# A change to a kernel

A Trainium2 kernel in raw Bass. Each change is traced through the code before it is run; then its result is given, and at the end why.

## The inputs

The reference program's inputs, by name, type and shape:

~~~text
L0_attn_x: float32 [2, 1024, 256]
L0_attn_Wqkv: float32 [256, 768]
L0_attn_Wproj: float32 [256, 256]
L0_attn_lambda_q1: float32 [8]
L0_attn_lambda_k1: float32 [8]
L0_attn_lambda_q2: float32 [8]
L0_attn_lambda_k2: float32 [8]
L0_ffn_w_router: float32 [256]
L0_ffn_wq: float32 [256, 2048]
L0_ffn_bq: float32 [2048]
L0_ffn_wk: float32 [256, 1024]
L0_ffn_bk: float32 [1024]
L0_ffn_wv: float32 [256, 1024]
L0_ffn_bv: float32 [1024]
L0_ffn_wo: float32 [2048, 256]
L0_ffn_w_gate: float32 [256, 1024]
L0_ffn_w_up: float32 [256, 1024]
L0_ffn_w_down: float32 [1024, 256]
L0_ffn_ln1_w: float32 [256]
L0_ffn_ln2_w: float32 [256]
L1_attn_memory: float32 [256, 128]
L1_attn_Wq: float32 [1024, 256]
L1_attn_Wk: float32 [1024, 128]
L1_attn_Wv: float32 [1024, 128]
L1_attn_Wo: float32 [256, 1024]
L1_attn_log_beta: float32 [8]
L1_attn_g_state: float32 [256]
L1_attn_b_state: float32 [256]
L1_attn_g_mem: float32 [128]
L1_attn_b_mem: float32 [128]
L1_ffn_W_fc: float32 [1024, 256]
L1_ffn_W_proj: float32 [256, 1024]
~~~

## The kernel

This version passes the check below. Parts that the changes do not touch are left out, as marked.

~~~python
from contextlib import ExitStack
import numpy as np
import concourse.bass as bass
from concourse import mybir
F32 = mybir.dt.float32
BF16 = mybir.dt.bfloat16
ALU = mybir.AluOpType
ACT = mybir.ActivationFunctionType
AX = mybir.AxisListType
ds = bass.ds
P = 128
B, T, D = 2, 1024, 256
# ... lines 13 to 58 left out
class Count:
    def __init__(self, eng, sem):
        self.eng, self.sem, self.n, self.base = eng, sem, 0, 0
    def step(self, ins):
        ins.then_inc(self.sem, 1)
        self.n += 1
        return ins
    def join(self):
        self.eng.wait_ge(self.sem, self.base + self.n)
    def link(self, ins):
        self.step(ins)
        self.join()
def attention_inputs(nc, K, w_qkv_in, x_in, lam_in):
    X, ident, qk_parts, VA = K.X, K.ident, K.qk_parts, K.VA
    with ExitStack() as ctx:
# ... lines 74 to 114 left out
        def _(pool):
# ... lines 116 to 120 left out
            c.join()
# ... lines 122 to 127 left out
            c.join()
            c.step(pool.memset(VA[:, :, :, VD0:VD0 + 1], 1.0))
            c.join()
# ... lines 131 to 144 left out
            c.join()
        @block.vector
        def _(dve):
# ... lines 148 to 159 left out
            c.join()
            dve.tensor_reduce(lam_s[:, 0:2], lam_t[:], AX.X, ALU.add).then_inc(s_lame, 1)
            dve.wait_ge(s_lame, 2)
            c.link(dve.tensor_tensor(lam_s[:, 0:1], lam_s[:, 3:4], lam_s[:, 2:3], ALU.subtract))
# ... lines 164 to 166 left out
            def normal(g):
                dve.wait_ge(s_turned, g)
                for k in range(GT):
                    dve.tensor_scalar(xn[:, k, :], X[:, ds(g * GT + k, 1), :], mv[:, ds(g * GT + k, 1), 0],
                                      rstd[:, ds(g * GT + k, 1)], ALU.subtract, ALU.mult).then_inc(s_xn, 1)
            def in_order(g, last=False):
                dve.wait_ge(s_parts, 16 * g)
                for j in range(4):
                    dve.wait_ge(s_hi, 4 * g + j + 1)
                    dve.tensor_tensor(rest[:, j, :], qk_ps[:, j, :], parts[:, j, 0, :], ALU.subtract).then_inc(s_rest, 1)
# ... lines 177 to 181 left out
                for j in range(4):
                    dve.wait_ge(s_mid, 4 * g + j + 1)
                    dve.tensor_tensor(parts[:, j, 2, :], rest[:, j, :], parts[:, j, 1, :], ALU.subtract).then_inc(s_lo, 1)
# ... lines 185 to 231 left out
def attention_heads(nc, K):
# ... lines 233 to 237 left out
    with ExitStack() as ctx:
# ... lines 239 to 352 left out
        def _(dve):
# ... lines 354 to 367 left out
            def split(h):
# ... lines 369 to 375 left out
                dve.tensor_tensor(mrest[:, 1, :], m, msplit[:, 0, :], ALU.subtract).then_inc(s_mdve, 1)
# ... lines 377 to 379 left out
                dve.tensor_tensor(mrest[:, 2, :], mrest[:, 1, :], msplit[:, 1, :], ALU.subtract).then_inc(s_mdve, 1)
                done(4)
                dve.tensor_copy(msplit[:, 2, :], mrest[:, 2, :]).then_inc(s_msp, 1)
            def outputs(h):
                dve.wait_ge(s_ons, h.count(2, 2))
                dve.wait_ge(s_tn, h.count(1, 1))
                dve.reciprocal(rec[:], ONS[:, :, :, VD0]).then_inc(s_rec, 1)
# ... lines 387 to 449 left out
        def _(pe):
# ... lines 451 to 470 left out
            def maxima(h):
# ... lines 472 to 474 left out
                for u in range(FIRST, NU):
                    unit_scores(first, u)
                    yield
                for u in range(FIRST):
# ... lines 479 to 483 left out
                    yield
# ... lines 485 to 554 left out
def add_normalised(nc, ctx, K, name, semaphore):
# ... lines 556 to 560 left out
    class Tail:
        added = s_add
        scaled = s_ys
        def vector(self, dve, y_ps, g, between=None):
# ... lines 565 to 573 left out
            for k in range(GT):
                dve.tensor_scalar(ys[:, k, :], y_ps[:, k, :], mv[:, k, 0:1], rstd[:, k:k + 1], ALU.subtract,
# ... lines 576 to 677 left out
def route(nc, K, w):
    HS, ET, SEL = K.HS, K.ET, K.SEL
    with ExitStack() as ctx:
# ... lines 681 to 691 left out
        before = sb("b0_before", [P, P])
# ... lines 693 to 716 left out
        def _(pool):
# ... lines 718 to 722 left out
            c.join()
# ... lines 724 to 727 left out
            c.join()
# ... lines 729 to 733 left out
        def _(dve):
# ... lines 735 to 741 left out
            with dve.Fori(0, NT) as t:
                dve.tensor_scalar(HS[:, ds(t, 1), :], K.X[:, ds(t, 1), :], mv[:, ds(t, 1), 0], rstd[:, ds(t, 1)],
                                  ALU.subtract, ALU.mult).then_inc(s_hs, 1)
# ... lines 745 to 758 left out
            for t in range(NT):
                b, i = divmod(t, TB)
# ... lines 761 to 835 left out
def routed_ffn(nc, K):
    XS, ROPE = K.XS, K.ROPE
    NQ = H1 + KV1
    with ExitStack() as ctx:
# ... lines 840 to 903 left out
        def _(dve):
# ... lines 905 to 912 left out
            for n in range(4):
                b, c = divmod(n, 2)
# ... lines 915 to 920 left out
            def reciprocals(g):
                hh = slice(2 * g, 2 * g + 2)
                dve.wait_ge(s_ex, 4 * g + 4)
                dve.reciprocal(rden[:, hh, :], den[:, hh, :]).then_inc(s_rd, 1)
# ... lines 925 to 944 left out
            for u in range(FF1 // P):
# ... lines 946 to 948 left out
                c.link(dve.reciprocal(e2[:, u % 2, :], e2[:, u % 2, :]))
# ... lines 950 to 953 left out
            c.link(dve.reciprocal(gg[:], gs1[:]))
# ... lines 955 to 959 left out
            c.join()
# ... lines 961 to 993 left out
        def _(pe):
# ... lines 995 to 1010 left out
            for n in range(4):
                b, c = divmod(n, 2)
# ... lines 1013 to 1055 left out
                    values(g - 1)
            turn(H1 // 2 - 1)
            values(H1 // 2 - 1)
            pe.wait_ge(s_oc, H1 // 2)
            for b in range(B):
                for hd in range(H1):
                    ins = pe.matmul(y_ps[:, b, :], aT[:, hd, b * P:(b + 1) * P], K.w_o[:, hd, :], start=(hd == 0),
                                    stop=(hd == H1 - 1))
            ins.then_inc(s_y, 1)
            turn_h(pe, 1)
            pe.wait_ge(s_hT, 2)
            for u in range(FF1 // P):
                if u >= 4:
                    pe.wait_ge(s_m, u - 3)
                for W, c0 in ((K.w_gate, 0), (K.w_up, S)):
                    for m in range(KC):
                        ins = pe.matmul(big[:, u % 4, c0:c0 + S], W[:, m, u * P:(u + 1) * P], hT[:, m, :],
                                        start=(m == 0), stop=(m == KC - 1))
                ins.then_inc(s_gu, 1)
            for b in range(B):
                for u in range(FF1 // P):
                    if b == 0:
                        pe.wait_ge(s_m, u + 1)
                    ins = pe.matmul(y_ps[:, b, :], mT[:, u, b * P:(b + 1) * P], K.w_down[:, u, :], start=(u == 0),
                                    stop=(u == FF1 // P - 1))
            ins.then_inc(s_y, 1)
def routed_output(nc, K):
    with ExitStack() as ctx:
        sem = Semaphores(nc, ctx)
        y_ps = ctx.enter_context(nc.psum_tensor("b2_y", [P, 2, GT, D], F32))
        out = ctx.enter_context(nc.sbuf_tensor("b2_out", [P, GT, D], F32))
        s_y, s_o = sem("b2_y_"), sem("b2_o_")
        tail = add_normalised(nc, ctx, K, "b2t", sem)
        ctx.callback(sem.clear)
        block = ctx.enter_context(nc.Block())
        @block.tensor
        def _(pe):
            for g in range(NG):
                if g >= 2:
                    pe.wait_ge(s_o, GT * (g - 1))
                for k in range(GT):
                    t = g * GT + k
                    ins = pe.matmul(y_ps[:, g % 2, k, :], K.ET[:, t, :], K.GX[:, t // TB, :], start=True, stop=True)
                ins.then_inc(s_y, 1)
        @block.vector
        def _(dve):
            for g in range(NG):
                dve.wait_ge(s_y, g + 1)
                dve.wait_ge(tail.scaled, GT * g)
                for k in range(GT):
                    t = g * GT + k
                    dve.scalar_tensor_tensor(out=out[:, k, :], in0=K.HS[:, t, :], scalar=K.NSEL[:, t:t + 1],
                                             in1=y_ps[:, g % 2, k, :], op0=ALU.mult, op1=ALU.add).then_inc(s_o, 1)
                dve.wait_ge(s_o, GT * g + GT)
                tail.vector(dve, out, g)
        @block.gpsimd
        def _(pool):
            for g in range(NG):
                tail.gpsimd(pool, g)
def load_routed(sp, K, w, s):
    n = 0
    kp = lambda a: a.rearrange("(c p) n -> p c n", p=P)
    row = lambda a, n_: a.rearrange("(a n) -> a n", a=1).broadcast_to([P, n_])
    for dst, src in ((K.w_router[:], row(w["w_router"], D)), (K.ln1[:], row(w["ln1_w"], D)), (K.ln2[:], row(w["ln2_w"], D)),
                     (K.b_v[:], row(w["bv"], KV1 * HD1)), (K.rope_tab[:], kp(w["rope"])),
                     (K.w_q[:], kp(w["wq"])), (K.w_k[:], kp(w["wk"])), (K.w_v[:], kp(w["wv"])), (K.w_o[:], kp(w["wo"])),
                     (K.w_gate[:], kp(w["w_gate"])), (K.w_up[:], kp(w["w_up"])), (K.w_down[:], kp(w["w_down"]))):
        sp.dma_start(dst, src).then_inc(s, 16)
        n += 16
    return n
def alloc_routed(nc, ctx, K):
    sb = lambda n, s, d=F32: ctx.enter_context(nc.sbuf_tensor(n, s, d))
    K.w_q, K.w_k, K.w_v = sb("w_q", [P, KC, H1 * HD1]), sb("w_k", [P, KC, KV1 * HD1]), sb("w_v", [P, KC, KV1 * HD1])
    K.w_o = sb("w_o", [P, H1 * HD1 // P, D])
    K.w_gate, K.w_up, K.w_down = sb("w_gate", [P, KC, FF1]), sb("w_up", [P, KC, FF1]), sb("w_down", [P, FF1 // P, D])
    K.w_router, K.ln1, K.ln2, K.b_v = sb("w_router", [P, D]), sb("ln1", [P, D]), sb("ln2", [P, D]), sb("b_v", [P, KV1 * HD1])
    K.rope_tab = sb("rope_tab", [P, TB, 2 * HD1])
    K.b_qk, K.b_qk_sw = sb("b_qk", [P, H1 + KV1]), sb("b_qk_sw", [P, H1 + KV1])
    K.HS, K.ET = sb("HS", [P, NT, D]), sb("ET", [P, NT, P])
    K.SCORE, K.SEL, K.NSEL = sb("SCORE", [P, NT]), sb("SEL", [P, NT]), sb("NSEL", [P, NT])
# ... lines 1136 to 1143 stand in the diff
    with ExitStack() as ctx:
        sb = lambda n, s, d=F32: ctx.enter_context(nc.sbuf_tensor("c0_" + n, s, d))
        sem = Semaphores(nc, ctx, "c0_")
        mem, WkT, WvT, WoT, Wq = K.memory, K.WkT, K.WvT, K.WoT, K.Wq
        stats, mv, rstd, mn, mnT = (sb("stats", [P, MC, 6]), sb("mv", [P, MC, 2]), sb("rstd", [P, MC]),
                                    sb("mn", [P, MC, MD]), sb("mnT", [P, NMEM]))
        g_mem, b_mem, beta = K.g_mem, K.b_mem, K.beta
        KT, VT = sb("KT", [P, 2, NMEM]), sb("VT", [P, 2, NMEM])
        tstats, tmv, trs, tvar = sb("tstats", [P, NT, 6]), sb("tmv", [P, NT, 2]), sb("trs", [P, NT]), sb("tvar", [P, NT])
        mT_ps = ctx.enter_context(nc.psum_tensor("c0_mT", [P, 512], F32))
        kv_ps = ctx.enter_context(nc.psum_tensor("c0_kv", [P, 2, 512], F32))
        pr_ps = ctx.enter_context(nc.psum_tensor("c0_pr", [P, 3, 512], F32))
        s_ld = K.s_mem
        s_st, s_pool, s_rs, s_mn, s_T, s_mT, s_kv, s_kvc, s_pr, s_prc, s_beta, s_trs, s_t = (
            sem(n) for n in "st pool rs mn T mT kv kvc pr prc beta trs t".split())
        ctx.callback(sem.clear)
        block = ctx.enter_context(nc.Block())
        @block.sync
        def _(sp):
            load_memory(sp, K, w)
            load_ffn(sp, K, K.w_ffn)
        @block.gpsimd
        def _(pool):
            c = Count(pool, s_pool)
            pool.wait_ge(s_st, 2 * MC)
            c.link(pool.tensor_scalar(rstd[:], mv[:, :, 1], LN_EPS, None, ALU.add))
            pool.tensor_tensor(rstd[:], rstd[:], K.mhalf[:, 0:MC], ALU.pow).then_inc(s_rs, 1)
            pool.wait_ge(s_t, 2 * NT)
            c.link(pool.tensor_scalar(trs[:], tmv[:, :, 1], LN_EPS, None, ALU.add))
            c.link(pool.tensor_tensor(trs[:], trs[:], K.mhalf[:], ALU.pow))
            c.link(pool.tensor_tensor(tvar[:], tmv[:, :, 1], trs[:], ALU.mult))
            c.link(pool.tensor_tensor(tvar[:], tvar[:], trs[:], ALU.mult))
            c.link(pool.tensor_scalar(tvar[:], tvar[:], LN_EPS, None, ALU.add))
            c.link(pool.tensor_tensor(tvar[:], tvar[:], K.mhalf[:], ALU.pow))
            c.link(pool.tensor_tensor(K.x_rstd[:], trs[:], tvar[:], ALU.mult))
        @block.vector
        def _(dve):
            for t in range(NT):
                dve.bn_stats(tstats[:, t, :], K.X[:, t, :]).then_inc(s_t, 1)
            dve.wait_ge(s_t, NT)
            for t in range(NT):
                dve.bn_aggr(tmv[:, t, :], tstats[:, t, :]).then_inc(s_t, 1)
            dve.wait_ge(s_ld, 16 * K.MEM_LOADS)
            for k in range(MC):
                dve.bn_stats(stats[:, k, :], mem[:, k, :]).then_inc(s_st, 1)
            dve.wait_ge(s_st, MC)
            for k in range(MC):
                dve.bn_aggr(mv[:, k, :], stats[:, k, :]).then_inc(s_st, 1)
            dve.wait_ge(s_rs, 1)
            for k in range(MC):
                dve.tensor_scalar(mn[:, k, :], mem[:, k, :], mv[:, k, 0:1], rstd[:, k:k + 1], ALU.subtract,
                                  ALU.mult).then_inc(s_mn, 1)
            dve.wait_ge(s_beta, 1)
            dve.tensor_scalar(beta[:], beta[:], 0.5, None, ALU.mult).then_inc(s_beta, 1)
            dve.wait_ge(s_T, 1)
            dve.tensor_scalar(mnT[:], mT_ps[:, 0:NMEM], g_mem[:, 0:1], b_mem[:, 0:1], ALU.mult, ALU.add).then_inc(s_mT, 1)
            dve.wait_ge(s_t, 2 * NT)
            dve.tensor_copy(K.x_mean[:], tmv[:, :, 0])
            for h in range(H2):
                for n, dst in ((0, K.M), (2, K.VO)):
                    dve.wait_ge(s_pr, 3 * h + n + 1)
                    dve.tensor_copy(dst[:, :, h, :], pr_ps[:, n, :].rearrange("p (m n) -> p m n", m=2)).then_inc(s_prc, 1)
        @block.scalar
        def _(act):
            act.wait_ge(s_ld, 16 * K.MEM_LOADS)
            act.activation(beta[:], beta[:], ACT.Exp).then_inc(s_beta, 1)
            act.wait_ge(s_beta, 2)
            for h in range(H2):
                act.wait_ge(s_kv, h + 1)
                if h >= 2:
                    act.wait_ge(s_pr, 3 * h - 3)
                act.activation(KT[:, h % 2, :], kv_ps[:, h % 2, 0:NMEM], ACT.Identity, scale=beta[:, h:h + 1]).then_inc(s_kvc, 1)
                act.activation(VT[:, h % 2, :], kv_ps[:, h % 2, NMEM:2 * NMEM], ACT.Copy).then_inc(s_kvc, 1)
                act.wait_ge(s_pr, 3 * h + 2)
                act.activation(K.G[:, :, h, :], pr_ps[:, 1, :].rearrange("p (m n) -> p m n", m=2), ACT.Copy).then_inc(s_mT, 1)
        @block.tensor
        def _(pe):
            pe.wait_ge(s_mn, MC)
            for k in range(MC):
                ins = pe.transpose(mT_ps[:, k * P:(k + 1) * P], mn[:, k, :], K.ident[:])
            ins.then_inc(s_T, 1)
            pe.wait_ge(s_mT, 1)
            def keys_values(h):
                if h >= 2:
                    pe.wait_ge(s_kvc, 2 * (h - 1))
                pe.matmul(kv_ps[:, h % 2, 0:NMEM], WkT[:, h * HD2:(h + 1) * HD2], mnT[:], start=True, stop=True)
                pe.matmul(kv_ps[:, h % 2, NMEM:2 * NMEM], WvT[:, h * HD2:(h + 1) * HD2], mnT[:], start=True,
                          stop=True).then_inc(s_kv, 1)
            keys_values(0)
            for h in range(H2):
                if h + 1 < H2:
                    keys_values(h + 1)
                pe.wait_ge(s_kvc, 2 * h + 2)
                KTh, VTh = KT[:, h % 2, :], VT[:, h % 2, :]
                pe.wait_ge(s_prc, 2 * h)
                pe.wait_ge(s_mT, h + 1)
                for n, (L, R) in enumerate(((Wq[:, h, :], KTh), (VTh, KTh), (VTh, WoT[:, h, :]))):
                    for m in range(2):
# ... lines 1242 to 1252 stand in the diff
        sb = lambda n, s, d=F32: ctx.enter_context(nc.sbuf_tensor("c1_" + n, s, d))
        sem = Semaphores(nc, ctx, "c1_")
        sems = lambda n: [sem(f"{n}{c}") for c in range(CHAINS)]
        xs, hT = sb("xs", [P, CHAINS, D]), sb("hT", [P, CHAINS, KC, P])
        R, wT = sb("R", [P, CHAINS, H2, NMEM]), sb("wT", [P, CHAINS, H2, MC, P])
        x8, nd, nd2 = (sb(n, [P, CHAINS, H2, 8]) for n in ("x8", "nd", "nd2"))
        stat, mm = sb("stat", [P, CHAINS, H2, 6]), sb("mm", [P, CHAINS, H2, 2])
        S1, S2, u, v, q, l, nt = (sb(n, [P, CHAINS, H2]) for n in ("S1", "S2", "u", "v", "q", "l", "negtau"))
        ystat, ymv, yr, ys = sb("ystat", [P, CHAINS, 6]), sb("ymv", [P, CHAINS, 2]), sb("yr", [P, CHAINS]), sb("ys", [P, CHAINS, D])
        Z = sb("Z", [P, CHAINS, H2, NMEM])
        z_ps = ctx.enter_context(nc.psum_tensor("c1_z", [P, H2, NMEM], F32))
        T_ps = ctx.enter_context(nc.psum_tensor("c1_T", [P, H2, NMEM], F32))
        (s_xs, s_hps, s_hT, s_z, s_tau, s_small, s_ra, s_rp, s_T, s_w, s_y, s_yst, s_pool, s_yr, s_ys, s_add, s_zc) = (
            sems(n) for n in "xs hps hT z tau small ra rp T w y yst pool yr ys add zc".split())
        ctx.callback(sem.clear)
        block = ctx.enter_context(nc.Block())
# ... lines 1269 to 1275 stand in the diff
                    behind = k < LAG * c
                    if regs is None:
                        if not behind:
                            phase((k - LAG * c) % PHASES, c, (0, 0))
                    else:
                        phase((k - LAG * c) % PHASES, c, (regs[c], -c - behind))
            for k in range(PHASES):
                slot(k, None)
            at_end()
            with eng.Fori(1, TILES) as t:
                regs = [t] + [eng.snap(t + c) for c in range(1, CHAINS)]
                for k in range(PHASES):
                    slot(k, regs)
                at_end()
            for k in range(LAG * (CHAINS - 1)):
                for c in turn_of(k, scores):
                    if k < LAG * c:
                        phase((k - LAG * c) % PHASES, c, (TILES - 1, 0))
            at_end()
        def turn_of(k, scores=0):
            def rank(c):
                step, p = where((k - LAG * c) % PHASES)
                return 1 if (step, p) == (STEPS, 0) else -10 if step in (-1, STEPS) else -p if p else scores
            return sorted(range(CHAINS), key=rank)
        def uses(kinds):
            return [(k, c, (k - LAG * c) % PHASES) for k in range(PHASES) for c in turn_of(k)
                    if where((k - LAG * c) % PHASES) in kinds]
        SCORES = uses([(step, 0) for step in range(STEPS + 1)])
        WEIGHTS = uses([(-1, 0)] + [(step, NR + 1) for step in range(STEPS)])
        def freed(pe, order, k, c, t):
            n = [(cc, kk) for _, cc, kk in order].index((c, k))
            late = lambda slot, chain: slot < LAG * chain
            for back in range(1, len(order) + 1):
                slot, chain, phase = order[n - back]
                shift = late(order[n][0], c) - late(slot, chain) - (n < back)
                tile = t[1] + shift
                if not isinstance(t[0], int) or 0 <= t[0] + tile < TILES:
                    break
            else:
                return
            step, p = where(phase)
            if step == -1:
                sem, per_tile, more = s_hT, KC, KC
            elif step == STEPS:
                sem, per_tile, more = s_ys, 1, 1
            elif p == 0:
                sem, per_tile, more = s_zc, 4 * STEPS, 4 * (step + 1)
            else:
                sem, per_tile, more = s_w, 4 * STEPS, 4 * (step + 1)
            pe.wait_ge(sem[chain], passed((t[0], tile), per_tile, more))
        @block.vector
        def _(dve):
            def long_ops(k, c, t, e):
                step, p = where(k)
                if step == -1:
                    dve.wait_ge(s_hps[c], passed(t, 1, 0))
                    dve.tensor_scalar(xs[:, c, :], K.X[:, ds(passed(t, CHAINS, c), 1), :], K.x_mean[:, ds(passed(t, CHAINS, c), 1)],
                                      K.x_rstd[:, ds(passed(t, CHAINS, c), 1)], ALU.subtract, ALU.mult).then_inc(s_xs[c], 1)
                elif step == STEPS and p == 0:
                    dve.wait_ge(s_y[c], passed(t, 1, 1))
                    dve.bn_stats(ystat[:, c, :], z_ps[:, 0, :]).then_inc(s_yst[c], 1)
                    hold(dve, s_yst[c], passed(t, 2, 1), K.s_held)
                    dve.bn_aggr(ymv[:, c, :], ystat[:, c, :]).then_inc(s_yst[c], 1)
                elif step == STEPS:
                    dve.wait_ge(s_yr[c], passed(t, 1, 1))
                    dve.tensor_scalar(ys[:, c, :], z_ps[:, 0, :], ymv[:, c, 0:1], yr[:, c:c + 1], ALU.subtract,
                                      ALU.mult).then_inc(s_ys[c], 1)
                elif step < STEPS and p == 0:
                    if step == 0:
                        dve.wait_ge(s_add[c], passed(t, 1, 0))
                    e.base, e.n = passed(t, PER_STEP * STEPS, 0), PER_STEP * step
                    for b in range(4):
                        hold(dve, s_zc[c], passed(t, 4 * STEPS, 4 * step + b + 1), K.s_held)
                        for h in (2 * b, 2 * b + 1):
                            e.step(dve.max(x8[:, c, h, :], Z[:, c, h, :]))
                            yield
                elif step < STEPS and p <= NR:
                    r = p - 1
                    e.base, e.n = passed(t, PER_STEP * STEPS, 0), PER_STEP * step + START + sum(ROUND[:r])
                    dve.wait_ge(s_tau[c], passed(t, (NR + 1) * STEPS, (NR + 1) * step + 1 + r))
                    n0 = e.n
                    for h in DVE_HEADS:
                        e.step(dve.tensor_scalar(R[:, c, h, :], Z[:, c, h, :], nt[:, c, h:h + 1], 0.0, ALU.add, ALU.max))
                    for n, h in enumerate(ACT_HEADS + POOL_HEADS + DVE_HEADS):
                        if h in ACT_HEADS:
                            dve.wait_ge(s_ra[c], passed(t, NA * (NR + 1) * STEPS, NA * ((NR + 1) * step + r) + n + 1))
                        elif h in POOL_HEADS:
                            dve.wait_ge(s_rp[c], passed(t, NP * (NR + 1) * STEPS, NP * ((NR + 1) * step + r) + n - NA + 1))
                        else:
                            dve.wait_ge(s_small[c], e.base + (n0 + h - DVE_HEADS[0] + 1))
                        e.step(dve.bn_stats(stat[:, c, h, :], R[:, c, h, :]))
                        yield
                elif step < STEPS and p == NR + 1:
                    e.base, e.n = passed(t, PER_STEP * STEPS, 0), PER_STEP * step + START + sum(ROUND)
                    dve.wait_ge(s_tau[c], passed(t, (NR + 1) * STEPS, (NR + 1) * (step + 1)))
                    for h in DVE_HEADS:
                        e.step(dve.tensor_scalar(R[:, c, h, :], Z[:, c, h, :], nt[:, c, h:h + 1], 0.0, ALU.add, ALU.max))
            def short_ops(k, c, t, e):
                step, p = where(k)
                if step in (-1, STEPS):
                    return
                if p == 0:
                    e.join()
                    x0 = x8[:, c, :, 0:1]
                    e.step(dve.tensor_tensor(nd[:, c], x0.broadcast_to([P, H2, 8]), x8[:, c], ALU.subtract))
                    yield
                    e.join()
                    e.step(dve.tensor_reduce(S1[:, c], nd[:, c], AX.X, ALU.add))
                    e.step(dve.tensor_tensor(nd2[:, c], nd[:, c], nd[:, c], ALU.mult))
                    yield
                    e.join()
                    e.step(dve.tensor_reduce(S2[:, c], nd2[:, c], AX.X, ALU.add))
                    e.step(dve.tensor_tensor(q[:, c], S1[:, c], S1[:, c], ALU.mult))
                    yield
                    e.join()
                    e.step(dve.scalar_tensor_tensor(out=u[:, c], in0=S2[:, c], scalar=-8.0, in1=q[:, c], op0=ALU.mult, op1=ALU.add))
                    yield
                    e.join()
                    e.step(dve.tensor_scalar(u[:, c], u[:, c], 8.0, 0.0, ALU.add, ALU.max))
                    yield
                    e.join()
                    e.step(dve.scalar_tensor_tensor(out=v[:, c], in0=u[:, c], scalar=ROOT_SLOPE, in1=S1[:, c], op0=ALU.mult,
                                                    op1=ALU.add))
                    yield
                    e.join()
                    e.step(dve.tensor_scalar(v[:, c], v[:, c], ROOT_AT_0, 0.125, ALU.add, ALU.mult))
                    yield
                    e.join()
# ... lines 1404 to 1411 stand in the diff
                    r = p - 1
                    e.join()
                    halves = stat[:, c].rearrange("p h (e s) -> p h e s", e=2)
                    mean, m2 = halves[:, :, :, 1], halves[:, :, :, 2]
                    e.step(dve.tensor_tensor(l[:, c], mean[:, :, 0], mean[:, :, 1], ALU.add))
# ... lines 1417 to 1461 stand in the diff
            def flush(chains):
                for c in chains:
                    for _ in pending.pop(c, ()):
                        pass
            def phase(k, c, t):
                e = Count(dve, s_small[c])
                flush([c])
                for _ in long_ops(k, c, t, e):
                    for other in pending.values():
                        next(other, None)
                pending[c] = short_ops(k, c, t, e)
            in_turn(dve, phase, lambda: flush(list(pending)))
        @block.gpsimd
        def _(pool):
            def phase(k, c, t):
                step, p = where(k)
                if step == STEPS and p == 0:
                    hold(pool, s_yst[c], passed(t, 2, 2), K.s_held)
                    pool.tensor_scalar(yr[:, c:c + 1], ymv[:, c, 1:2], LN_EPS, None, ALU.add).then_inc(s_pool[c], 1)
                    pool.wait_ge(s_pool[c], passed(t, 1, 1))
                    pool.tensor_tensor(yr[:, c:c + 1], yr[:, c:c + 1], K.mhalf[:, 0:1], ALU.pow).then_inc(s_yr[c], 1)
                elif step == STEPS:
                    pool.wait_ge(s_ys[c], passed(t, 1, 1))
                    x = K.X[:, ds(passed(t, CHAINS, c), 1), :]
                    pool.tensor_tensor(x, x, ys[:, c:c + 1, :], ALU.add).then_inc(s_add[c], 1)
                elif step < STEPS and 1 <= p <= NR + 1:
                    hold(pool, s_tau[c], passed(t, (NR + 1) * STEPS, (NR + 1) * step + p), K.s_held)
                    for h in POOL_HEADS:
                        pool.tensor_scalar(R[:, c, h, :], Z[:, c, h, :], nt[:, c, h:h + 1], 0.0, ALU.add,
                                           ALU.max).then_inc(s_rp[c], 1)
            in_turn(pool, phase)
        @block.scalar
        def _(act):
            def phase(k, c, t):
                step, p = where(k)
                if step == -1:
                    act.wait_ge(s_hps[c], passed(t, 1, 1))
                    for m in range(KC):
                        act.activation(hT[:, c, m, :], T_ps[:, 0, m * P:(m + 1) * P], ACT.Identity, scale=K.g_state[:, m:m + 1],
                                       bias=K.b_state[:, m:m + 1]).then_inc(s_hT[c], 1)
                elif step < STEPS and p == 0:
                    for b in range(4):
                        act.wait_ge(s_z[c], passed(t, 4 * STEPS, 4 * step + b + 1))
                        act.activation(Z[:, c, 2 * b:2 * b + 2, :], z_ps[:, 2 * b:2 * b + 2, :], ACT.Copy).then_inc(s_zc[c], 1)
                elif step < STEPS and 1 <= p <= NR + 1:
                    act.wait_ge(s_tau[c], passed(t, (NR + 1) * STEPS, (NR + 1) * step + p))
                    for h in ACT_HEADS:
                        act.activation(R[:, c, h, :], Z[:, c, h, :], ACT.Relu, bias=nt[:, c, h:h + 1]).then_inc(s_ra[c], 1)
                elif step < STEPS and p == NR + 2:
                    for b in range(4):
                        act.wait_ge(s_T[c], passed(t, 4 * STEPS, 4 * step + b + 1))
                        act.activation(wT[:, c, 2 * b:2 * b + 2].rearrange("p h m t -> p h (m t)"), T_ps[:, 2 * b:2 * b + 2, :],
                                       ACT.Square).then_inc(s_w[c], 1)
            in_turn(act, phase)
        @block.tensor
        def _(pe):
            def phase(k, c, t):
                step, p = where(k)
                if step == -1:
                    pe.wait_ge(s_xs[c], passed(t, 1, 1))
                    freed(pe, WEIGHTS, k, c, t)
                    for m in range(KC):
                        ins = pe.transpose(T_ps[:, 0, m * P:(m + 1) * P], xs[:, c, m * P:(m + 1) * P], K.ident[:])
                    ins.then_inc(s_hps[c], 1)
                elif step == STEPS and p == 0:
                    pe.wait_ge(s_w[c], passed(t, 4 * STEPS, 4 * STEPS))
                    freed(pe, SCORES, k, c, t)
                    for h in range(H2):
                        for m in range(MC):
                            ins = pe.matmul(z_ps[:, 0, :], wT[:, c, h, m, :], K.VO[:, m, h, :], start=(h == 0 and m == 0),
                                            stop=(h == H2 - 1 and m == MC - 1))
                    ins.then_inc(s_y[c], 1)
                elif step == STEPS:
                    pass
                elif p == 0:
                    freed(pe, SCORES, k, c, t)
                    if step == 0:
                        pe.wait_ge(s_hT[c], passed(t, KC, KC))
                    for b in range(4):
                        if step > 0:
                            pe.wait_ge(s_w[c], passed(t, 4 * STEPS, 4 * (step - 1) + b + 1))
                        for h in (2 * b, 2 * b + 1):
                            for m in range(2):
                                L, Rr = (hT[:, c, m, :], K.M) if step == 0 else (wT[:, c, h, m, :], K.G)
                                ins = pe.matmul(z_ps[:, h, :], L, Rr[:, m, h, :], start=(m == 0), stop=(m == 1))
                        ins.then_inc(s_z[c], 1)
                elif p == NR + 1:
                    freed(pe, WEIGHTS, k, c, t)
                    for b in range(4):
                        for h in (2 * b, 2 * b + 1):
                            if h in ACT_HEADS:
                                pe.wait_ge(s_ra[c], passed(t, NA * (NR + 1) * STEPS, NA * ((NR + 1) * step + NR) + ACT_HEADS.index(h) + 1))
                            elif h in POOL_HEADS:
                                pe.wait_ge(s_rp[c], passed(t, NP * (NR + 1) * STEPS, NP * ((NR + 1) * step + NR) + POOL_HEADS.index(h) + 1))
                            else:
                                pe.wait_ge(s_small[c], passed(t, PER_STEP * STEPS, PER_STEP * step + START + sum(ROUND) + DVE_HEADS.index(h) + 1))
                        for h in (2 * b, 2 * b + 1):
                            for m in range(MC):
                                ins = pe.transpose(T_ps[:, h, m * P:(m + 1) * P], R[:, c, h, m * P:(m + 1) * P], K.ident[:])
# ... lines 1561 to 1566 stand in the diff
    K.g_state, K.b_state = sb("g_state", [P, KC]), sb("b_state", [P, KC])
    K.x_mean, K.x_rstd = sb("x_mean", [P, NT]), sb("x_rstd", [P, NT])
def alloc_memory_inputs(nc, ctx, K):
    sb = lambda n, s, d=F32: ctx.enter_context(nc.sbuf_tensor(n, s, d))
    K.memory, K.WkT, K.WvT = sb("memory", [P, MC, MD]), sb("WkT", [P, H2 * HD2]), sb("WvT", [P, H2 * HD2])
    K.WoT, K.Wq = sb("WoT", [P, H2, D]), sb("Wq", [P, H2, D])
    K.g_mem, K.b_mem, K.beta = sb("g_mem", [P, 1]), sb("b_mem", [P, 1]), sb("beta", [P, H2])
    K.s_mem = ctx.enter_context(nc.semaphore("s_mem"))
def load_memory(sp, K, w):
    row = lambda a, n_: a.rearrange("(a n) -> a n", a=1).broadcast_to([P, n_])
    col = lambda a, m=0: a.rearrange("(p a) -> p a", a=1)[m * P:(m + 1) * P, :]
    K.MEM_LOADS = 0
    for dst, src in ((K.memory[:], w["memory"].rearrange("(c p) d -> p c d", p=P)), (K.g_mem[:], col(w["g_mem"])),
                     (K.b_mem[:], col(w["b_mem"])), (K.beta[:], row(w["log_beta"], H2)), (K.WkT[:], w["WkT"]),
                     (K.WvT[:], w["WvT"]), (K.Wq[:], w["Wq"].rearrange("(h p) c -> p h c", p=P)),
                     (K.WoT[:], w["WoT"].rearrange("(h p) c -> p h c", p=P)),
                     *((dst[:, m:m + 1], col(w[n], m)) for dst, n in ((K.g_state, "g_state"), (K.b_state, "b_state"))
                       for m in range(KC))):
        sp.dma_start(dst, src).then_inc(K.s_mem, 16)
        K.MEM_LOADS += 1
FF3, WG = 1024, 64
HC = FF3 // P
NWG = D * FF3 // P // WG
RMS3_EPS = float(np.finfo(np.float32).eps)
THRESHOLD = 0.5 + 2.0 ** -9
def ternary_weights(nc, K, w):
    with ExitStack() as ctx:
        sb = lambda n, s, d=F32: ctx.enter_context(nc.sbuf_tensor("d0_" + n, s, d))
        sem = Semaphores(nc, ctx, "d0_")
        W = K.W_nat
        Wb, A, Bq = sb("Wb", [P, 2, NWG, WG], BF16), sb("A", [P, 2, NWG, WG]), sb("B", [P, 2, NWG, WG])
        tot, scale_bf, scale, thr = (sb("tot", [P, 2, NWG]), sb("scale_bf", [P, 2, NWG], BF16), sb("scale", [P, 2, NWG]),
                                     sb("thr", [P, 2, NWG]))
        stats, mv, rstd = sb("stats", [P, NT, 6]), K.ffn_mv, K.ffn_rstd
        turned = ctx.enter_context(nc.psum_tensor("d0_turned", [P, 8, 512], F32))
        s_wb, s_abs, s_dve, s_w, s_T, s_c, s_st, s_pool = (sem(n) for n in "wb abs dve w T c st pool".split())
        ctx.callback(sem.clear)
        block = ctx.enter_context(nc.Block())
        @block.scalar
        def _(act):
            act.wait_ge(K.s_ffn, 32)
            for n in range(2):
                act.activation(Wb[:, n], W[:, n], ACT.Copy).then_inc(s_wb, 1)
            for n in range(2):
                act.wait_ge(s_wb, n + 1)
                act.activation(A[:, n], Wb[:, n], ACT.Abs).then_inc(s_abs, 1)
            for q in range(8):
                act.wait_ge(s_T, q + 1)
                if q < 4:
                    act.activation(K.W1T[:, :, q * 256:(q + 1) * 256], turned[:, q, :].rearrange("p (m r) -> p m r", m=KC),
                                   ACT.Copy).then_inc(s_c, 1)
                else:
                    act.activation(K.W2T[:, 2 * (q - 4):2 * (q - 4) + 2, :], turned[:, q, :].rearrange("p (u r) -> p u r", u=2),
                                   ACT.Copy).then_inc(s_c, 1)
        @block.gpsimd
        def _(pool):
            c = Count(pool, s_pool)
            pool.wait_ge(s_st, 2 * NT)
            c.link(pool.tensor_scalar(rstd[:], mv[:, :, 1], LN_EPS, None, ALU.add))
            c.link(pool.tensor_tensor(rstd[:], rstd[:], K.mhalf[:], ALU.pow))
        @block.vector
        def _(dve):
            e = Count(dve, s_dve)
            for t in range(NT):
                dve.bn_stats(stats[:, t, :], K.X[:, t, :]).then_inc(s_st, 1)
            dve.wait_ge(s_st, NT)
            for t in range(NT):
                dve.bn_aggr(mv[:, t, :], stats[:, t, :]).then_inc(s_st, 1)
            wide = lambda a, n: a[:, n].rearrange("p (g a) -> p g a", a=1).broadcast_to([P, NWG, WG])
            for n in range(2):
                dve.wait_ge(s_abs, n + 1)
                e.link(dve.tensor_reduce(tot[:, n], A[:, n], AX.X, ALU.add))
                e.link(dve.tensor_scalar(scale_bf[:, n], tot[:, n], 1.0 / WG, None, ALU.mult))
                e.link(dve.tensor_scalar(scale_bf[:, n], scale_bf[:, n], 1e-8, None, ALU.max))
                e.link(dve.tensor_copy(scale[:, n], scale_bf[:, n]))
                e.link(dve.tensor_scalar(thr[:, n], scale[:, n], THRESHOLD, None, ALU.mult))
                e.step(dve.tensor_tensor(A[:, n], Wb[:, n], wide(thr, n), ALU.is_gt))
                e.link(dve.scalar_tensor_tensor(out=Bq[:, n], in0=Wb[:, n], scalar=-1.0, in1=wide(thr, n), op0=ALU.mult,
                                                op1=ALU.is_gt))
                e.link(dve.tensor_tensor(A[:, n], A[:, n], Bq[:, n], ALU.subtract))
                e.link(dve.tensor_tensor(A[:, n], A[:, n], wide(scale, n), ALU.mult))
                e.link(dve.tensor_tensor(A[:, n], A[:, n], W[:, n], ALU.subtract))
# ... lines 1649 to 1667 left out
def ternary_ffn(nc, K, out):
    with ExitStack() as ctx:
# ... lines 1670 to 1707 left out
        def _(dve):
            def normal(g):
                dve.wait_ge(s_T, g)
                for k in range(GT):
                    dve.tensor_scalar(xn[:, k, :], K.X[:, ds(g * GT + k, 1), :], mv[:, ds(g * GT + k, 1), 0],
                                      rstd[:, ds(g * GT + k, 1)], ALU.subtract, ALU.mult).then_inc(s_xn, 1)
# ... lines 1714 to 1870 left out
~~~

## The check

Each version is built for the chip and then run in the instruction-level simulator with its race detector on. The run must end, and the outputs must be finite and agree with the reference within bounds. A version can fail by a data race, a semaphore race, a deadlock, NaN or inf, wrong values, a read of memory that it has not written, or a refusal by the build. The simulator fills memory that was never written with NaN and refuses most reads of bytes that still belong to an earlier tile.

## Change 1, to the kernel above

~~~diff
--- before.py
+++ after.py
@@ -1136,8 +1136,8 @@
     K.XS, K.GX, K.ROPE = sb("XS", [P, B, D + 1]), sb("GX", [P, B, D]), sb("ROPE", [P, 2, S])
 STEPS, H2, HD2, NMEM, MD = 3, 8, 128, 256, 128
 MC = NMEM // P
-CHAINS, LAG = 4, 4
-ROUNDS = (1, 1, 0, 0)
+CHAINS, LAG, SLOTS, REST = 4, 4, 7, 99
+ROUNDS = 3
 POOL_HEADS, DVE_HEADS = (6, 7), ()
 ACT_HEADS = tuple(h for h in range(H2) if h not in POOL_HEADS + DVE_HEADS)
 def memory_products(nc, K, w):
@@ -1242,11 +1242,11 @@
                         ins = pe.matmul(pr_ps[:, n, m * 256:(m + 1) * 256], L[:, m * P:(m + 1) * P], R, start=True, stop=True)
                     ins.then_inc(s_pr, 1)
 def memory_attention(nc, K):
-    PHASES = 1 + 7 * STEPS + 2
+    NR = ROUNDS
+    PHASES = 1 + SLOTS * STEPS + 2
     NA, NP, ND = len(ACT_HEADS), len(POOL_HEADS), len(DVE_HEADS)
-    NR = len(ROUNDS)
-    START = H2 + 10
-    ROUND = [ND + H2 + (6 if n == 0 else 7 + 4 * n) for n in ROUNDS]
+    START = H2 + 12
+    ROUND = [ND + H2 + 9] * NR
     PER_STEP = START + sum(ROUND) + ND
     TILES = NT // CHAINS
     with ExitStack() as ctx:
@@ -1269,7 +1269,8 @@
         def passed(t, per_tile, more):
             return per_tile * t[0] + (per_tile * t[1] + more)
         def where(k):
-            return (-1, 0) if k == 0 else divmod(k - 1, 7)
+            step, p = (-1, 0) if k == 0 else divmod(k - 1, SLOTS)
+            return step, {0: 0, 1: REST}.get(p, p - 1)
         def in_turn(eng, phase, at_end=lambda: None, scores=0):
             def slot(k, regs):
                 for c in turn_of(k, scores):
@@ -1404,8 +1405,13 @@
                     e.step(dve.tensor_tensor(v[:, c], v[:, c], nd[:, c, :, 7], ALU.max))
                     yield
                     e.join()
-                    dve.scalar_tensor_tensor(out=nt[:, c], in0=v[:, c], scalar=1.0, in1=x8[:, c, :, 0], op0=ALU.min,
-                                             op1=ALU.subtract).then_inc(s_tau[c], 1)
+                    e.step(dve.scalar_tensor_tensor(out=l[:, c], in0=v[:, c], scalar=1.0, in1=x8[:, c, :, 0], op0=ALU.min,
+                                                    op1=ALU.subtract))
+                    e.step(dve.tensor_tensor(q[:, c], v[:, c], nd[:, c, :, 7], ALU.subtract))
+                    yield
+                    e.join()
+                    dve.scalar_tensor_tensor(out=nt[:, c], in0=q[:, c], scalar=-RELAX, in1=l[:, c], op0=ALU.mult,
+                                             op1=ALU.add).then_inc(s_tau[c], 1)
                     assert e.n == PER_STEP * step + START
                     yield
                 elif p <= NR:
@@ -1417,45 +1423,26 @@
                     e.step(dve.scalar_tensor_tensor(out=mm[:, c], in0=mean, scalar=float(P), in1=mean, op0=ALU.mult, op1=ALU.mult))
                     yield
                     e.join()
-                    e.step(dve.reciprocal(l[:, c], l[:, c]))
                     e.step(dve.tensor_tensor(mm[:, c], mm[:, c], m2, ALU.add))
                     yield
                     e.join()
                     e.step(dve.tensor_tensor(q[:, c], mm[:, c, :, 0], mm[:, c, :, 1], ALU.add))
                     yield
                     e.join()
-                    if ROUNDS[r] == 0:
-                        e.step(dve.scalar_tensor_tensor(out=u[:, c], in0=q[:, c], scalar=1.0, in1=l[:, c], op0=ALU.subtract,
-                                                        op1=ALU.mult))
-                        yield
-                        e.join()
-                    else:
-                        e.step(dve.tensor_scalar(v[:, c], q[:, c], 0.5, 0.5, ALU.mult, ALU.add))
-                        yield
-                        e.join()
-                        for n in range(ROUNDS[r]):
-                            if n:
-                                e.step(dve.tensor_scalar(v[:, c], v[:, c], 0.5, None, ALU.mult))
-                                yield
-                                e.join()
-                            e.step(dve.reciprocal(u[:, c], v[:, c]))
-                            yield
-                            e.join()
-                            e.step(dve.tensor_tensor(u[:, c], u[:, c], q[:, c], ALU.mult))
-                            yield
-                            e.join()
-                            e.step(dve.tensor_tensor(v[:, c], u[:, c], v[:, c], ALU.add))
-                            yield
-                            e.join()
-                        e.step(dve.scalar_tensor_tensor(out=v[:, c], in0=v[:, c], scalar=-0.5, in1=q[:, c], op0=ALU.mult,
-                                                        op1=ALU.add))
-                        yield
-                        e.join()
-                        e.step(dve.tensor_tensor(u[:, c], v[:, c], l[:, c], ALU.mult))
-                        yield
-                        e.join()
-                    dve.scalar_tensor_tensor(out=nt[:, c], in0=u[:, c], scalar=-0.5 / P if ROUNDS[r] == 0 else -1.0 / P,
-                                             in1=nt[:, c], op0=ALU.mult, op1=ALU.add).then_inc(s_tau[c], 1)
+                    e.step(dve.scalar_tensor_tensor(out=v[:, c], in0=q[:, c], scalar=1.0, in1=l[:, c], op0=ALU.add, op1=ALU.mult))
+                    e.step(dve.tensor_scalar(u[:, c], q[:, c], 3.0, 1.0, ALU.mult, ALU.add))
+                    yield
+                    e.join()
+                    e.step(dve.reciprocal(v[:, c], v[:, c]))
+                    e.step(dve.scalar_tensor_tensor(out=u[:, c], in0=q[:, c], scalar=1.0, in1=u[:, c], op0=ALU.subtract,
+                                                    op1=ALU.mult))
+                    yield
+                    e.join()
+                    e.step(dve.tensor_tensor(u[:, c], u[:, c], v[:, c], ALU.mult))
+                    yield
+                    e.join()
+                    dve.scalar_tensor_tensor(out=nt[:, c], in0=u[:, c], scalar=-0.25 / P, in1=nt[:, c], op0=ALU.mult,
+                                             op1=ALU.add).then_inc(s_tau[c], 1)
                     assert e.n == PER_STEP * step + START + sum(ROUND[:r + 1])
                     yield
             pending = {}
@@ -1561,6 +1548,7 @@
                         ins.then_inc(s_T[c], 1)
             in_turn(pe, phase, scores=-9)
 ROOT_SLOPE, ROOT_AT_0 = 0.5 * 8.0 ** -0.5, 0.5 * 8.0 ** 0.5
+RELAX = 0.4
 def alloc_memory(nc, ctx, K):
     sb = lambda n, s, d=F32: ctx.enter_context(nc.sbuf_tensor(n, s, d))
     K.M, K.G, K.VO = sb("mem_M", [P, 2, H2, NMEM]), sb("mem_G", [P, 2, H2, NMEM]), sb("mem_VO", [P, 2, H2, D])
~~~

### Trace

1. The diff in order.
 - Constants: `CHAINS, LAG, SLOTS, REST = 4, 4, 7, 99`, and `ROUNDS = 3` replaces the tuple.
 - Counters: `NR`, `PHASES`, `START`, `ROUND`. These feed waits on `s_small`, `s_tau`, `s_ra` and `s_rp`.
 - `where`: slot 1 of each step becomes `REST`, and later slots shift down by one.
 - Start estimate: the `nt` write becomes writes of `l` and `q`, a join, then `nt` with `RELAX`.
 - Round: the reciprocal of `l` and the branch on `ROUNDS[r]` go; a rational formula over `v`, `u`, `q`, `l` comes.
 - `RELAX = 0.4` is added at module level. No tile, PSUM tensor or semaphore is added.

2. `where` by hand. k=0 gives (-1,0). k=1 gives (0,0), k=2 (0,99), k=3,4,5 (0,1),(0,2),(0,3), k=6 (0,4), k=7 (0,5). k=8 gives (1,0), and k=21 (2,5). PHASES = 1+21+2 = 24, so k=22 is (3,0) and k=23 is (3,99). Does (3,99) lose the final work? The final branches on DVE and GpSimd are `elif step == STEPS:` after `step == STEPS and p == 0`, so 99 enters them as 1 did. The question closes.

3. Does any engine misread 99 inside a step? DVE `long_ops` tests `p <= NR` and `p == NR + 1`; GpSimd and ScalarE test `1 <= p <= NR + 1`; ScalarE tests `p == NR + 2`; TensorE tests `p == 0` and `p == NR + 1`. All are false. `short_ops` tests `p == 0` and `p <= NR`, both false, so an empty generator is stored. What remains is `flush([c])`, which emits the start estimate's remaining operations one slot earlier than round 1 needs them. They contain only `e.join()` waits on DVE's own earlier instructions, so this adds no cross-engine dependency.

4. PSUM sharing. Scores fall on k=1,8,15,22, and weight transposes on k=0,6,13,20. Before, `p == NR + 1` was 5 at k=6; now it is 4 at k=6, the same slot. Squares stay at k=7,14,21. With lag 4 the score slots are {1,8,15,22}, {5,12,19,2}, {9,16,23,6}, {13,20,3,10}, all distinct. Weight slots collide only between a step -1 entry and a transpose, for example slot 0 (chain 0 k=0, chain 1 k=20). Rank gives -10 against -4 both in `uses` and in TensorE's `turn_of(k, -9)`, so `freed` describes the issued order. Slot 0's second user waits for `s_hT[0]`, which ScalarE raises in its own first place of that slot.

5. Could the new ranks deadlock? REST has rank -99 and does no waiting outside DVE. For the others ScalarE, GpSimd and DVE share one order: step -1 or STEPS at -10, squares -5, weight relus -4, rounds -3 to -1, scores 0, final product 1. TensorE puts scores at -9, before transposes. A score of step 1 or 2 waits for `s_w` of the same chain, whose squares were one slot earlier, a score of step 0 for `s_hT` of the same chain, raised in its entry one slot earlier, and each for `s_zc` or `s_ys` of the previous user. At slot 23 chain 2's score follows chain 0's (3,0) of slot 22 and waits `s_ys[0]`, issued by DVE at rank -10 in slot 23. Chains 1, 2 and 3 are at k=19, 15, 11 there, namely (2,3), (2,0), (1,2), all ranked later. There is no cycle.

6. Counts at the start. `dve.max` gives 8. Short steps: nd 1, S1 2, nd2 3, S2 4, q 5, u 6, u 7, v 8, v 9, v max 10, l 11, q 12. That is 20 = H2+12, and the assertion holds.

7. Counts in a round. ND=0 and bn_stats gives 8. Then l 1, mm 2, mm+m2 3, q 4, v 5, u 6, reciprocal 7, u 8, product 9: 17 = 8+9. PER_STEP = 20+51 = 71. Step 0's rounds end at 37, 54, 71, and step 1 begins at 71. The last step ends at 213 = 71*3, which is the next tile's base.

8. `s_tau` rises once at the start and once per round: 4 per step, 12 per tile. Round r waits 4*step+1+r, and the p=4 relus wait 4*(step+1). ScalarE and GpSimd wait 4*step+p for p=1..4. Producers and waits agree. `s_ra` gets 6*4*3 = 72 per tile and `s_rp` 24, both following NR.

9. Is the new start sequence ordered on DVE? The Trainium skill's VectorE page says same-engine read-after-write needs a semaphore despite DRAIN. `l` and `q` are written after the join covering `v`; both are stepped and joined before `nt` reads them. Old `q` was read by the first `u`, joined long before. `l` is next written in round 1, after that phase waits `s_tau`, which the `nt` instruction itself raises.

10. Round ordering. `v` and `u` read `q` and `l` after the join on q. They are joined before `reciprocal(v)` and `(q-1)*u`, both elementwise in place on separate buffers. Those are joined before `u*v`, and that before `nt`. `nt`'s older readers are complete: DVE waited `s_ra` and `s_rp` before bn_stats. Across steps, TensorE's transposes waited those same counters, then squares, scores and `s_zc` precede the next start estimate. Operands remain SBUF fp32, same start partition.

11. Is the arithmetic sound? `q` is the sum of r squared, and 128*l is the sum of r. The update is tau += (q-1)(3q+1)/(4(q+1)) / sum. At q=1+e the numerator is e/2 + e²/8 - e³/16, matching q-sqrt(q) to third order. With two equal leaders, a=1: q=2, sum=2, step .2917, a=.7083 against .7071.

12. Can `l` reach 0 and the reciprocal produce inf? The start is a = min(v,1) - 0.4(v-nd7), with v >= nd7. Since S1 squared <= 8*S2, u <= 8 and v-nd7 <= .354, so a >= .6v for v<=1 and at least .858 otherwise. v has a floor of sqrt(8)/16 = .177, so a is positive and the top element's r is positive. In a round the step is below .75*q/sum <= .75a, so a stays positive; for q<1 it grows. The reciprocal is safe.

13. Are three rounds enough? For 256 equal entries a starts near .212, q about 11.5; a round gives about .074, then near .0625. For a uniform density with a 1.5 times too large, the ratios run 1.5, 1.053, 1.0008, then about 1e-6 or less. A steep tail converges more slowly, and the bounds are not printed; this is the remaining doubt.

14. `RELAX` is a module global read when `memory_attention` runs, so its later line is harmless. No printed line still indexes `ROUNDS`. `s_small` now peaks lower: 71 per step against 84.

15. Weighing. No ordering, count or build fault appears. The riskiest new access is `nt` reading `l` and `q` just written, closed by the `e.join()` before it. The likeliest failure would be residual error after three rounds, and the hand cases converge. The forecast is a pass.

Verdict before the run: it passes the check (chance of passing: 84 in 100).

### Result

The version passed the check. It also gave the right result on a Trainium2 chip.

## Why change 1 passed

A near version deadlocked:

~~~text
DeadlockException: Deadlock detected!
simulate(): machine quiescent with 12 timeline(s) still parked — deadlock:
  Core 0: ACT waits for PE, PE waits for ACT.
  The program has branches, so an instruction said to be still to come may never run.
  Core 0: ACT is stuck at I-14029 (Activation, kernel.py:1486): c1_hps0 (Sem235) is 1 and must be >= 2. PE I-15293 (Matmult, kernel.py:1510) would add 1, but comes 1 instruction after I-15292, where PE is stuck.
[cut]
~~~

From that version to this one:

~~~diff
--- before.py
+++ after.py
@@ -1137,5 +1137,5 @@
 STEPS, H2, HD2, NMEM, MD = 3, 8, 128, 256, 128
 MC = NMEM // P
-CHAINS, LAG, SLOTS = 4, 4, 7
+CHAINS, LAG, SLOTS, REST = 4, 4, 7, 99
 ROUNDS = 3
 POOL_HEADS, DVE_HEADS = (6, 7), ()
@@ -1270,5 +1270,6 @@
             return per_tile * t[0] + (per_tile * t[1] + more)
         def where(k):
-            return (-1, 0) if k == 0 else divmod(k - 1, SLOTS)
+            step, p = (-1, 0) if k == 0 else divmod(k - 1, SLOTS)
+            return step, {0: 0, 1: REST}.get(p, p - 1)
         def in_turn(eng, phase, at_end=lambda: None, scores=0):
             def slot(k, regs):
~~~

The fragile place is the reuse of `T_ps`. When a chain enters a tile, TensorE waits on `s_xs` and then calls `freed(pe, WEIGHTS, k, c, t)` before its transposes, while ScalarE takes that entry first in its slot (rank -10) and waits on `s_hps`.

With plain `divmod(k - 1, SLOTS)` and `NR = 3`, transposes move to k = 5, 12, 19 and squares to k = 6, 13, 20. Chain 1's transposes at k=19 fall in slot 23, just before chain 0's entry in slot 0. The entry then needs `s_w[1]`, raised by chain 1's squares. ScalarE issues those in slot 0 at rank -5, after its wait for `s_hps[0]`. TensorE raises `s_hps[0]` only after `freed`. The message fits: `c1_hps0` is 1 and must reach 2, and PE is parked one instruction earlier. The message says that PE waits for ACT, and of the two waits at the entry, `s_xs` is raised by DVE and `s_w[1]` by ScalarE, so PE is parked on `s_w[1]`.

`return step, {0: 0, 1: REST}.get(p, p - 1)` restores transposes to k = 6, 13, 20. The use before each entry is then in slot 21, 1, 6 or 10 for entries in slots 0, 4, 8, 12, with squares in slots 22, 2, 7, 11. ScalarE issues them before the entry. The rule comes from the code: an in-order engine must not wait for its partner ahead of the instruction that the partner needs before it can meet that wait.

The trace in hindsight. No step about order or counts proved false here. One figure in step 13 is slightly off: for the uniform density, the ratio after 1.053 is about 1.0007, not 1.0008, which does not change its conclusion. Step 4 came nearest: it found the transposes still at k=6 and the squares at 7, 14, 21, which is what avoids the deadlock. It examined only two users sharing slot 0. Step 5 concluded "There is no cycle" after testing scores and the slot 23 case; it never tested an entry's `s_w` wait against squares queued behind ScalarE's `s_hps` wait, the cycle of the near version. The counts recompute: 20, 17, 71 and 213, and 84 before. The result settles step 13's doubt about three rounds for the tested inputs, in the simulator and on the chip; other inputs were not run.

To carry over. When a change removes a phase from a staggered schedule over a shared PSUM buffer, list the previous user of the buffer for every entry and check that the engine freeing it issues that work before its own wait on the entry.
